# Re-scheduling of the layernorm prologue: normalisation of tiles 6 and 7, their transposes and evacuations, and the first products

A Trainium2 kernel in raw Bass for eight cores, reviewed for correctness before it was run.

## The reference

~~~python
import numpy as np
import jax
import jax.numpy as jnp
def _softmax(x, axis=-1):
    return jax.nn.softmax(x, axis=axis)
def _gelu(x):
    return jax.nn.gelu(x, approximate=True)
def _silu(x):
    return jax.nn.silu(x)
def _sigmoid(x):
    return jax.nn.sigmoid(x)
def _layernorm(x, axis=-1, eps=1e-5):
    m = jnp.mean(x, axis=axis, keepdims=True)
    v = jnp.var(x, axis=axis, keepdims=True)
    return (x - m) / jnp.sqrt(v + eps)
def _scatter_add(tgt, idx, src, axis=0):
    return tgt.at[idx].add(src)
def _segment_sum(src, seg, n):
    return jax.ops.segment_sum(src, seg, n)
kernel_name = 'mk_prb_d1_jaxref_2048_968005'
def setup_inputs(seed: int = 0):
    np.random.seed(seed)
    _w = jnp.asarray
    def _L0_attn_setup():
        import jax, jax.numpy as jnp
        import numpy as np
        HIDDEN = 2048
        INTER = 4096
        KCONV = 4096
        DT_RANK = 128
        SSM_N = 16
        B_SZ, SEQ = (2, 4096)
        key = jax.random.key(seed)
        ks = jax.random.split(key, 8)
        s = 0.02
        return {'hidden_states': jax.random.normal(ks[0], (B_SZ, SEQ, HIDDEN), jnp.float32), 'W_in': jax.random.normal(ks[1], (2 * INTER, HIDDEN), jnp.float32) * s, 'conv_w': jax.random.normal(ks[2], (INTER, KCONV), jnp.float32) * s, 'W_x': jax.random.normal(ks[3], (DT_RANK + 2 * SSM_N, INTER), jnp.float32) * s, 'W_dt': jax.random.normal(ks[4], (INTER, DT_RANK), jnp.float32) * s, 'b_dt': jax.random.normal(ks[5], (INTER,), jnp.float32) * s, 'D': jnp.ones((INTER,), jnp.float32), 'W_out': jax.random.normal(ks[6], (HIDDEN, INTER), jnp.float32) * s}
    _L0_attn_in = _L0_attn_setup()
    def _L0_ffn_setup():
        import jax, jax.numpy as jnp
        import numpy as np
        B, P = (32, 256)
        DIMS = [2048, 4096, 4096, 2048]
        key = jax.random.key(seed)
        ks = jax.random.split(key, 7)
        def lin(k, fan_out, fan_in):
            s = 1.0 / np.sqrt(fan_in)
            return jax.random.uniform(k, (fan_out, fan_in), jnp.float32, -s, s)
        return {'classifier_input': jax.random.normal(ks[0], (B, P, DIMS[0]), jnp.float32), 'W1': lin(ks[1], DIMS[1], DIMS[0]), 'b1': jax.random.uniform(ks[2], (DIMS[1],), jnp.float32, -0.02, 0.02), 'W2': lin(ks[3], DIMS[2], DIMS[1]), 'b2': jax.random.uniform(ks[4], (DIMS[2],), jnp.float32, -0.02, 0.02), 'W3': lin(ks[5], DIMS[3], DIMS[2]), 'b3': jax.random.uniform(ks[6], (DIMS[3],), jnp.float32, -0.02, 0.02)}
    _L0_ffn_in = _L0_ffn_setup()
    _d = {
        "L0_attn_hidden_states": _L0_attn_in["hidden_states"],
        "L0_attn_W_in": _L0_attn_in["W_in"],
        "L0_attn_conv_w": _L0_attn_in["conv_w"],
        "L0_attn_W_x": _L0_attn_in["W_x"],
        "L0_attn_W_dt": _L0_attn_in["W_dt"],
        "L0_attn_b_dt": _L0_attn_in["b_dt"],
        "L0_attn_D": _L0_attn_in["D"],
        "L0_attn_W_out": _L0_attn_in["W_out"],
        "L0_ffn_W1": _L0_ffn_in["W1"],
        "L0_ffn_b1": _L0_ffn_in["b1"],
        "L0_ffn_W2": _L0_ffn_in["W2"],
        "L0_ffn_b2": _L0_ffn_in["b2"],
        "L0_ffn_W3": _L0_ffn_in["W3"],
        "L0_ffn_b3": _L0_ffn_in["b3"],
    }
    _x0 = _d["L0_attn_hidden_states"]
    _d["L0_attn_hidden_states"] = jax.random.normal(jax.random.fold_in(jax.random.key(seed), 1), (1, 8192, 2048), dtype=_x0.dtype)
    del _x0
    return _d
def reference(L0_attn_hidden_states, L0_attn_W_in, L0_attn_conv_w, L0_attn_W_x, L0_attn_W_dt, L0_attn_b_dt, L0_attn_D, L0_attn_W_out, L0_ffn_W1, L0_ffn_b1, L0_ffn_W2, L0_ffn_b2, L0_ffn_W3, L0_ffn_b3):
    def _L0_attn_ref(hidden_states, W_in, conv_w, W_x, W_dt, b_dt, D, W_out):
        import jax, jax.numpy as jnp
        import numpy as np
        HIDDEN = 2048
        INTER = 4096
        KCONV = 4096
        DT_RANK = 128
        SSM_N = 16
        B_SZ, SEQ = (2, 4096)
        xz = jnp.einsum('bsh,ih->bsi', hidden_states, W_in)
        x, z = jnp.split(xz, 2, axis=-1)
        x = jnp.einsum('bsk,ik->bsi', x, conv_w)
        x_proj = jnp.einsum('bsi,pi->bsp', x, W_x)
        delta_raw = x_proj[..., :DT_RANK]
        B = x_proj[..., DT_RANK:DT_RANK + SSM_N]
        C = x_proj[..., DT_RANK + SSM_N:]
        delta = jax.nn.softplus(jnp.einsum('bsr,ir->bsi', delta_raw, W_dt))
        y = x * D
        z = jax.nn.silu(z)
        return jnp.einsum('bsi,hi->bsh', y * z, W_out)
    def _L0_ffn_ref(classifier_input, W1, b1, W2, b2, W3, b3):
        import jax, jax.numpy as jnp
        import numpy as np
        B, P = (32, 256)
        DIMS = [2048, 4096, 4096, 2048]
        x = classifier_input
        x = jax.nn.relu(jnp.einsum('bpd,hd->bph', x, W1) + b1)
        x = jax.nn.relu(jnp.einsum('bpd,hd->bph', x, W2) + b2)
        out = jnp.einsum('bpd,od->bpo', x, W3) + b3
        return out
    x = L0_attn_hidden_states
    xn = _layernorm(x, axis=-1)
    x = x + _L0_attn_ref(xn, L0_attn_W_in, L0_attn_conv_w, L0_attn_W_x, L0_attn_W_dt, L0_attn_b_dt, L0_attn_D, L0_attn_W_out) + _L0_ffn_ref(xn, L0_ffn_W1, L0_ffn_b1, L0_ffn_W2, L0_ffn_b2, L0_ffn_W3, L0_ffn_b3)
    return x
~~~

## The kernel before

This version passed the check below.

~~~python
import numpy as np
import ml_dtypes
from contextlib import ExitStack
import concourse.bass as bass
import concourse.mybir as mybir
from concourse.bass_utils import run_bass_kernel_spmd
F32 = mybir.dt.float32
F16 = mybir.dt.float16
BF16 = mybir.dt.bfloat16
AF = mybir.ActivationFunctionType
ALU = mybir.AluOpType
HID = 2048
INTER = 4096
SEQ = 8192
N_CORES = 8
TC = SEQ // N_CORES
NT = TC // 128
TH = 512
NPAIR = 16
NCH = 4
CW = 256
NRING = 7
BLK = {"11": 0, "22": 1, "12": 2, "21": 3}
FM = [
    dict(w="WX", nk=8, kind="copy", dst="X1S", src=None),
    dict(w="WZ", nk=8, kind="silu", dst="ZS", src=None),
    dict(w="W1", nk=8, kind="relu", bcol=0, dst="H1S", src=None),
    dict(w="WC", nk=16, kind="gate", dst="GS", src="X1S"),
    dict(w="W2", nk=16, kind="relu", bcol=32, dst="H2S", src="H1S"),
]
TM = [
    dict(w="WO", src="GS"),
    dict(w="W3", src="H2S"),
]
class Ctr:
    def __init__(self, name):
        self.name = name
        self.v = 0
        self.h = None
class Line:
    def __init__(self):
        self.ops = []
        self.met = {}
    def need(self, *toks):
        for t in toks:
            if t is None:
                continue
            c, v = t
            if self.met.get(c, 0) < v:
                self.met[c] = v
                self.ops.append(lambda e, c=c, v=v: e.wait_ge(c.h, v))
    def do(self, fn, c=None, n=1):
        if c is None:
            self.ops.append(fn)
            return None
        c.v += n
        self.ops.append(lambda e: fn(e).then_inc(c.h, n))
        return (c, c.v)
def build_program():
    nc = bass.Bass("TRN2", target_bir_lowering=False)
    dram = {}
    def din(name, shape, dt):
        dram[name] = nc.dram_tensor(name, shape, dt, kind="ExternalInput")
    din("X", [TC, HID], F32)
    for st in FM:
        din(st["w"], [128, NPAIR * 4 * st["nk"] * 128], F16)
    for st in TM:
        din(st["w"], [128, NCH * 4 * 16 * CW], F16)
    din("CONST", [128, 97], F32)
    din("IDH", [128, 128], BF16)
    din("BB3", [128, HID], F32)
    dram["OUT"] = nc.dram_tensor("OUT", [TC, HID], F32, kind="ExternalOutput")
    for name in ("X1S", "ZS", "H1S", "GS", "H2S"):
        dram[name] = nc.dram_tensor(name, [128, 4 * 16 * TH], BF16, kind="Internal")
    sp, pool, pe, dve, act = Line(), Line(), Line(), Line(), Line()
    ctrs = []
    def ctr(name):
        c = Ctr(name)
        ctrs.append(c)
        return c
    c_pe, c_act, c_dve, c_pool = ctr("pe"), ctr("act"), ctr("dve"), ctr("pool")
    c_wr = [ctr(f"wr{i}") for i in range(12)]
    c_wo = [ctr(f"wo{i}") for i in range(9)]
    c_xl = [ctr(f"xl{i}") for i in range(NT)]
    c_k = [ctr(f"k{i}") for i in range(2)]
    c_st = [ctr(f"st{i}") for i in range(3)]
    c_zl = [ctr(f"zl{i}") for i in range(3)]
    c_fl = [ctr(f"fl{i}") for i in range(7)]
    c_hl = [ctr(f"hl{i}") for i in range(4)]
    c_bx = [ctr(f"bx{i}") for i in range(2)]
    c_b3 = ctr("b3")
    c_rs = [ctr(f"rs{i}") for i in range(NRING)]
    with ExitStack() as ctx:
        def sb(name, cols, dt):
            return ctx.enter_context(nc.sbuf_tensor(name, [128, cols], dt))
        sF = sb("sF", 7 * 8192, BF16)
        sW = sb("sW", 9 * 4096, F16)
        sM = sb("sM", 5120, F32)
        sST = sb("sST", NT * 32, F32)
        sCN = sb("sCN", 97, F32)
        sID = sb("sID", 128, BF16)
        ps = [ctx.enter_context(nc.psum_tensor(f"ps{b}", [128, 512], F32)) for b in range(8)]
        for c in ctrs:
            c.h = ctx.enter_context(nc.semaphore(c.name))
        def f_at(slot, dt=BF16, lo=0, n=8192):
            ap = sF[:, slot * 8192 + lo:slot * 8192 + lo + n]
            return ap if dt == BF16 else ap.bitcast(dt)
        def f_f32(slot, half):
            return sF[:, slot * 8192 + half * 4096:slot * 8192 + (half + 1) * 4096].bitcast(F32)
        def e_buf(i):
            return sM[:, i * 512:(i + 1) * 512]
        def fbuf(i):
            return sM[:, 1024 + i * 512:1024 + (i + 1) * 512]
        def stg(i, q=None):
            ap = sM[:, 2048 + i * 1024:2048 + (i + 1) * 1024].bitcast(BF16)
            return ap if q is None else ap[:, q * 512:(q + 1) * 512]
        def ring(i):
            return sM[:, 1024 + i * 512:1024 + (i + 1) * 512]
        def b3_at(half):
            c0 = 1024 + NRING * 512 + half * CW
            return sM[:, c0:c0 + CW].unsqueeze(1).broadcast_to([128, 2, CW])
        def by_tiles(ap):
            return ap.rearrange("p (b i) -> p b i", b=2)
        tk_cn = act.do(lambda e: e.dma_start(sCN[:], dram["CONST"][:]), c_k[0], 16)
        tk_id = act.do(lambda e: e.dma_start(sID[:], dram["IDH"][:]), c_k[1], 16)
        def xt(j):
            if j < 6:
                return f_f32(4 + j // 2, j % 2)
            return sW[:, (j - 2) * 4096:(j - 1) * 4096].bitcast(F32)
        def xtm(j):
            return sM[:, (j % 4) * 1024:(j % 4 + 1) * 1024].bitcast(BF16)
        tk_x = {}
        tk_norm = {}
        def load_x(j):
            tk_x[j] = sp.do(lambda e: e.dma_start(xt(j), dram["X"][j * 128:(j + 1) * 128, :]),
                            c_xl[j], 16)
        pairs = [(si, p) for si in range(len(FM)) for p in range(NPAIR)]
        NG = len(pairs)
        gran = [None] * 18
        tk_wr = {}
        raw_at = {}
        def raw_base(g):
            nk = FM[pairs[g][0]]["nk"]
            return (g % 6) * 4096 if nk == 8 else ((g - 48) % 3) * 8192
        holder = [None] * 12
        next_w = [0]
        def load_ready(upto, ahead):
            while next_w[0] < min(NG, upto + 1 + ahead):
                g = next_w[0]
                n4 = 4 * FM[pairs[g][0]]["nk"] * 128
                places = range(raw_base(g) // 2048, (raw_base(g) + n4) // 2048)
                if any(holder[x] is not None and holder[x] > upto for x in places):
                    return
                load_w(g)
                for x in places:
                    holder[x] = g
                next_w[0] += 1
        def load_w(g):
            si, p = pairs[g]
            st = FM[si]
            nk = st["nk"]
            n = nk * 128
            base = raw_base(g)
            raw_at[g] = base
            g0, gn = base // 2048, 4 * n // 2048
            ci = 2 * (base // 4096)
            toks = [None, None]
            for a in ((1, 0) if g == 0 else (0, 1)):
                sp.need(*[gran[x] for x in range(g0 + a * gn // 2, g0 + (a + 1) * gn // 2)])
                c0 = (p * 4 + 2 * a) * n
                toks[a] = sp.do(
                    lambda e, a=a, c0=c0, base=base, n=n, w=st["w"]:
                    e.dma_start(sW[:, base + 2 * a * n:base + (2 * a + 2) * n],
                                dram[w][:, c0:c0 + 2 * n]),
                    c_wr[ci + a], 16)
            tk_wr[g] = toks
        def w_at(g, m):
            n = FM[pairs[g][0]]["nk"] * 128
            if m in (3, 7, 6, 4):
                c0 = raw_at[g] + {3: 0, 7: 1, 6: 2, 4: 3}[m] * n
            else:
                c0 = 24576 + (g % 2) * 6144 + {5: 0, 2: 1, 1: 2}[m] * 2048
            return c0, n
        tk_w = {}
        def w_op(line, c, out, a, b, sub):
            return line.do(lambda e: e.tensor_tensor(out, a, b, ALU.subtract if sub else ALU.add), c)
        def w_sum(g, m):
            c0, n = w_at(g, m)
            raw = [sW[:, raw_at[g] + i * n:raw_at[g] + (i + 1) * n] for i in range(4)]
            out = sW[:, c0:c0 + n]
            a, b, sub = {5: (0, 1, False), 2: (2, 3, False), 1: (0, 3, False),
                         6: (2, 0, True), 7: (1, 3, True)}[m]
            dve.need(tk_wr[g][0] if m == 5 else None, tk_wr[g][1] if m != 5 else None)
            if m in (5, 2, 1):
                dve.need(gran[c0 // 2048])
            else:
                dve.need(tk_w[(g, {6: 2, 7: 5}[m])], tk_w[(g, 1)])
            tk_w[(g, m)] = w_op(dve, c_dve, out, raw[a], raw[b], sub)
        form = {}
        form_tok = {}
        rawblk = {}
        def f_sum(si, m, out, a, b, sub, dt, nchunk, n, toks):
            got = []
            w = n // nchunk
            for i in range(nchunk):
                dve.need(*toks)
                o, x, y = (v[:, i * w:(i + 1) * w] for v in (out, a, b))
                got.append(w_op(dve, c_dve, o, x, y, sub))
            form[(si, m)] = out
            form_tok[(si, m)] = got
        tk_pe = {}
        def product(key, si, m, bank, g, extra):
            st = FM[si]
            nk = st["nk"]
            c0, _ = w_at(g, m)
            rhs = form[(si, m)]
            ftok = form_tok[(si, m)]
            per = nk // len(ftok)
            if m in (3, 4):
                pe.need(tk_wr[g][0 if m == 3 else 1])
            else:
                pe.need(tk_w[(g, m)])
            pe.need(*extra)
            first = m in (5, 2, 1)
            for k in range(nk):
                if k % per == 0:
                    pe.need(ftok[k // per])
                last = k == nk - 1
                def mm(e, k=k, st0=(first and k == 0), last=last):
                    return e.matmul(ps[bank][:], sW[:, c0 + k * 128:c0 + (k + 1) * 128],
                                    rhs[:, k * TH:(k + 1) * TH], start=st0, stop=last,
                                    skip_group_check=True)
                tk = pe.do(mm, c_pe if last else None)
            tk_pe[key] = tk
        for j in range(NT):
            load_x(j)
        load_ready(-1, 4)
        tk_rstd, tk_evac, bank_tok = {}, {}, {}
        EVB = [4, 5, 6, 7]
        evac_of = {}
        ev_n = [0]
        def stats_dve(j):
            sbase = j * 32
            dve.need(tk_x[j])
            for q in range(4):
                t = dve.do(lambda e, q=q: e.bn_stats(sST[:, sbase + q * 6:sbase + q * 6 + 6],
                                                     xt(j)[:, q * 512:(q + 1) * 512]), c_dve)
            dve.need(t)
            return dve.do(lambda e: e.bn_aggr(sST[:, sbase + 24:sbase + 26],
                                              sST[:, sbase:sbase + 24]), c_dve)
        def rstd_act(j, tok):
            sbase = j * 32
            act.need(tok, tk_cn)
            t = act.do(lambda e: e.activation(sST[:, sbase + 26:sbase + 27], sST[:, sbase + 25:sbase + 26],
                                              AF.Ln, bias=sCN[:, 96:97], scale=1.0), c_act)
            act.need(t)
            tk_rstd[j] = act.do(lambda e: e.activation(sST[:, sbase + 27:sbase + 28],
                                                       sST[:, sbase + 26:sbase + 27],
                                                       AF.Exp, bias=0.0, scale=-0.5), c_act)
        def norm(j, line, c):
            sbase = j * 32
            line.need(tk_rstd[j], tk_x[j])
            if j >= 4:
                line.need(tk_tr[j - 4])
            tk_norm[j] = line.do(lambda e: e.tensor_scalar(
                xtm(j), xt(j), sST[:, sbase + 24:sbase + 25], sST[:, sbase + 27:sbase + 28],
                ALU.subtract, ALU.mult), c)
        def negmean_dve(j):
            sbase = j * 32
            dve.need(tok_a[j])
            tk_neg[j] = dve.do(lambda e: e.tensor_scalar(
                sST[:, sbase + 29:sbase + 30], sST[:, sbase + 24:sbase + 25], -1.0, None, ALU.mult), c_dve)
        def nmr_act(j):
            sbase = j * 32
            act.need(tk_rstd[j], tk_neg[j])
            tk_nmr[j] = act.do(lambda e: e.activation(
                sST[:, sbase + 28:sbase + 29], sST[:, sbase + 29:sbase + 30], AF.Copy, bias=0.0,
                scale=sST[:, sbase + 27:sbase + 28]), c_act)
        def norm_act(j):
            sbase = j * 32
            act.need(tk_nmr[j], tk_x[j])
            if j >= 4:
                act.need(tk_tr[j - 4])
            tk_norm[j] = act.do(lambda e: e.activation(
                xtm(j), xt(j), AF.Identity, bias=sST[:, sbase + 28:sbase + 29],
                scale=sST[:, sbase + 27:sbase + 28]), c_act)
        tok_a = {}
        tk_nmr = {}
        tk_neg = {}
        tk_tr = {}
        tr_tok = {}
        def transposes(j):
            pe.need(tk_norm[j], tk_id)
            for q in ((0, 1) if j < 4 else (1, 0)):
                b = EVB[ev_n[0] % 4]
                pe.need(bank_tok.get(b))
                view = ps[b][:].bitcast(BF16)
                for kk in range(8):
                    k = q * 8 + kk
                    tok = pe.do(lambda e, k=k, kk=kk, view=view: e.transpose(
                        view[:, kk * 128:(kk + 1) * 128],
                        xtm(j)[:, k * 128:(k + 1) * 128], sID[:]), c_pe if kk == 7 else None)
                tr_tok[(j, q)] = (b, tok)
                ev_n[0] += 1
            tk_tr[j] = tok
        XN = {"22": (0, 0), "11": (0, 4096), "12": (2, 0), "21": (2, 4096)}
        def evac_tr(j, q, line):
            b, tok = tr_tok[(j, q)]
            blk = f"{q + 1}{j // 4 + 1}"
            s, lo = XN[blk]
            dst = f_at(s, F16, lo, 4096).rearrange("p (k t) -> p k t", k=8)[:, :, (j % 4) * 128:(j % 4 + 1) * 128]
            src = ps[b][:].bitcast(BF16).rearrange("p (k t) -> p k t", k=8)
            if line is dve:
                dve.need(tok)
                t = dve.do(lambda e: e.tensor_copy(dst, src), c_dve)
            else:
                act.need(tok)
                t = act.do(lambda e: e.activation(dst, src, AF.Copy, bias=0.0, scale=1.0), c_act)
            bank_tok[b] = evac_of[(j, q)] = t
            tk_evac.setdefault(blk, []).append(t)
        xn = {b: f_at(s, F16, lo, 4096) for b, (s, lo) in XN.items()}
        OUT1, OUT3, OUT4 = f_at(3, F16, 0, 4096), f_at(1, F16, 0, 4096), f_at(1, F16, 4096, 4096)
        def by_tile(ap, t):
            return ap.rearrange("p (k t) -> p k t", k=8)[:, :, t * 128:(t + 1) * 128]
        def tile_form(m, t):
            out, a, b, sub = {1: (OUT1, "11", "22", False), 3: (OUT3, "12", "22", True)}[m]
            dve.need(evac_of[(t, 0)] if m == 1 else evac_of[(t + 4, 0)], evac_of[(t + 4, 1)])
            tok = w_op(dve, c_dve, by_tile(out, t), by_tile(xn[a], t), by_tile(xn[b], t), sub)
            form[(0, m)], form_tok[(0, m)] = out, [tok]
        def S(j):
            tok_a[j] = stats_dve(j)
        def N(j):
            norm(j, dve, c_dve)
        def N_act(j):
            nmr_act(j)
            norm_act(j)
        def R(j):
            rstd_act(j, tok_a[j])
        def E(j, q, line=act):
            evac_tr(j, q, line)
        S(0)
        R(0)
        S(1)
        R(1)
        N(0)
        transposes(0)
        S(2)
        negmean_dve(2)
        N(1)
        transposes(1)
        E(0, 0)
        E(0, 1)
        R(2)
        N_act(2)
        transposes(2)
        S(3)
        R(3)
        E(1, 0)
        E(1, 1)
        S(4)
        negmean_dve(4)
        N(3)
        transposes(3)
        R(4)
        N_act(4)
        S(5)
        E(2, 0)
        E(2, 1)
        transposes(4)
        R(5)
        E(3, 0)
        E(3, 1)
        S(6)
        N(5)
        transposes(5)
        R(6)
        E(4, 1)
        E(4, 0)
        S(7)
        N(6)
        E(5, 1)
        R(7)
        E(5, 0, dve)
        transposes(6)
        w_sum(0, 2)
        for si in range(3):
            form[(si, 2)], form_tok[(si, 2)] = xn["11"], [tk_evac["11"][-1]]
        product((0, 2), 0, 2, 1, 0, [])
        N(7)
        transposes(7)
        E(6, 1)
        E(7, 1)
        gran[8] = gran[9] = tk_norm[6]
        gran[10] = gran[11] = tk_norm[7]
        load_ready(-1, 5)
        w_sum(0, 5)
        w_sum(1, 2)
        E(6, 0, dve)
        w_sum(1, 5)
        for si in range(3):
            form[(si, 5)], form_tok[(si, 5)] = xn["22"], [tk_evac["22"][-1]]
        E(7, 0, dve)
        for t in range(4):
            tile_form(1, t)
        w_sum(0, 1)
        product((0, 5), 0, 5, 0, 0, [])
        product((1, 2), 0, 2, 4, 1, [bank_tok[4]])
        product((1, 5), 0, 5, 3, 1, [])
        for t in range(4):
            tile_form(3, t)
        def early_forms():
            f_sum(0, 4, OUT4, xn["21"], xn["11"], True, F16, 2, 4096, [tk_evac["21"][-1], tk_evac["11"][-1]])
        def late_forms():
            f_sum(0, 6, xn["12"], xn["12"], xn["11"], False, F16, 2, 4096,
                  [form_tok[(0, 3)][-1], tk_evac["12"][-1]])
            f_sum(0, 7, xn["21"], xn["21"], xn["22"], False, F16, 2, 4096, [form_tok[(0, 4)][-1]])
            for si in (1, 2):
                for m in (1, 3, 4, 6, 7):
                    form[(si, m)], form_tok[(si, m)] = form[(0, m)], form_tok[(0, m)]
        tk_xc = {}
        def x_copy(j):
            rows = slice(j * 128, (j + 1) * 128)
            tk_xc[j] = act.do(lambda e: e.dma_start(dram["OUT"][rows, :], dram["X"][rows, :]), c_bx[j % 2], 16)
        tk_s2, tk_d, tk_e, tk_c22, tk_c11 = {}, {}, {}, {}, {}
        tk_o = {}
        tk_store = {}
        tk_z = {}
        stored = {}
        bank_a, bank_b, bank_c = {}, {}, {}
        def banks(g):
            s = g % 2
            return 3 * s, 3 * s + 1, 3 * s + 2
        def snap_b(g):
            _, b, _ = banks(g)
            act.need(tk_pe[(g, 2)], tk_c11.get(g - 2), tk_o.get((g - 2, "11")), tk_c22.get(g - 2))
            tk_s2[g] = act.do(lambda e: e.activation(e_buf(g % 2), ps[b][:], AF.Copy, bias=0.0, scale=1.0), c_act)
        def make_d(g):
            a, _, _ = banks(g)
            dve.need(tk_s2[g], tk_pe[(g, 5)])
            tk_d[g] = dve.do(lambda e: e.tensor_tensor(e_buf(g % 2), ps[a][:], e_buf(g % 2), ALU.add), c_dve)
        def make_e(g):
            _, _, c = banks(g)
            dve.need(tk_d[g], tk_pe[(g, 1)])
            tk_e[g] = dve.do(lambda e: e.tensor_tensor(e_buf(g % 2), ps[c][:], e_buf(g % 2), ALU.subtract), c_dve)
        def bias_of(st, p, half):
            col = st["bcol"] + half * 16 + p
            return sCN[:, col:col + 1]
        def d_of(p, half):
            return sCN[:, 64 + half * 16 + p:65 + half * 16 + p]
        def free_stage(line, g):
            line.need(tk_store.get(g - 3))
        def emit_final(g, blk, src, tok):
            si, p = pairs[g]
            st = FM[si]
            half = int(blk[0]) - 1
            dst = stg(g % 3, BLK[blk])
            kind = st["kind"]
            if kind == "gate":
                dve.need(tok, tk_z[g])
                tk_o[(g, blk)] = dve.do(lambda e: e.scalar_tensor_tensor(
                    dst, src, d_of(p, half), dst, ALU.mult, ALU.mult), c_dve)
                return
            act.need(tok)
            free_stage(act, g)
            if kind == "copy":
                fn = lambda e: e.activation(dst, src, AF.Copy, bias=0.0, scale=1.0)
            elif kind == "silu":
                fn = lambda e: e.activation(dst, src, AF.Silu, bias=0.0, scale=1.0)
            else:
                fn = lambda e: e.activation(dst, src, AF.Relu, bias=bias_of(st, p, half), scale=1.0)
            tk_o[(g, blk)] = act.do(fn, c_act)
        def close(g, m):
            a, b, _ = banks(g)
            si, p = pairs[g]
            direct = FM[si]["kind"] == "copy"
            blk = "22" if m == 6 else "11"
            bank = a if m == 6 else b
            dve.need(tk_pe[(g, m)], tk_e[g])
            if direct:
                free_stage(dve, g)
                out = stg(g % 3, BLK[blk])
            elif m == 6:
                dve.need(tk_o.get((g - 2, "22")))
                out = fbuf(g % 2)
            else:
                out = e_buf(g % 2)
            t = dve.do(lambda e: e.tensor_tensor(out, ps[bank][:], e_buf(g % 2), ALU.add), c_dve)
            (tk_c22 if m == 6 else tk_c11)[g] = t
            if direct:
                tk_o[(g, blk)] = t
            else:
                emit_final(g, blk, out, t)
        def store_pair(g):
            si, p = pairs[g]
            d = dram[FM[si]["dst"]][:, :].rearrange("p (b k t) -> p b k t", b=4, k=16)[:, :, p, :]
            pool.need(*[tk_o[(g, b)] for b in BLK])
            tk_store[g] = pool.do(
                lambda e: e.dma_start(d, stg(g % 3).rearrange("p (b t) -> p b t", b=4)), c_st[g % 3], 16)
            stored[FM[si]["dst"]] = [tk_store[x] for x in range(max(0, g - 2), g + 1)]
        def load_z(g):
            si, p = pairs[g]
            s = dram["ZS"][:, :].rearrange("p (b k t) -> p b k t", b=4, k=16)[:, :, p, :]
            pool.need(tk_store.get(g - 3), *stored["ZS"])
            tk_z[g] = pool.do(
                lambda e: e.dma_start(stg(g % 3).rearrange("p (b t) -> p b t", b=4), s), c_zl[g % 3], 16)
        SLOT = {3: {5: 4, 2: 5, 1: 0, 6: 6, 7: 3, 3: 1, 4: 2}}
        def follow(cur):
            return {5: cur[5], 2: cur[2], 1: cur[1], 6: cur[3], 7: cur[4], 3: cur[6], 4: cur[7]}
        for s in (4, 5, 6):
            SLOT[s] = follow(SLOT[s - 1])
        SRC = {3: "X1S", 4: "H1S", 5: "GS", 6: "H2S"}
        LAND = {"22": 5, "11": 2, "12": 6, "21": 7}
        tk_raw = {}
        def load_blk(s, blk, toks, q=pool):
            slot = SLOT[s][LAND[blk]]
            c = c_fl[slot] if q is pool else c_hl[BLK[blk]]
            q.need(*toks)
            q.need(*stored[SRC[s]])
            o = BLK[blk] * 8192
            tk_raw[(s, blk)] = q.do(lambda e: e.dma_start(f_at(slot), dram[SRC[s]][:, o:o + 8192]),
                                       c, 16)
        def new_forms(s, m, toks=()):
            def at(x):
                return f_at(SLOT[s][LAND[x]])
            if m in (5, 2):
                blk = {5: "22", 2: "11"}[m]
                form[(s, m)], form_tok[(s, m)] = at(blk), [tk_raw[(s, blk)]]
                return
            a, b, sub = {1: ("11", "22", False), 3: ("12", "22", True), 4: ("21", "11", True),
                         6: ("12", "11", False), 7: ("21", "22", False)}[m]
            need = [tk_raw[(s, a)], tk_raw[(s, b)], *toks]
            if m == 6:
                need.append(form_tok[(s, 3)][-1])
            if m == 7:
                need.append(form_tok[(s, 4)][-1])
            f_sum(s, m, f_at(SLOT[s][m]), at(a), at(b), sub, BF16, 4, 8192, need)
        def phase_a(g, between=None):
            si, _ = pairs[g]
            a, b, c = banks(g)
            if g > 1:
                product((g, 5), si, 5, a, g, [tk_c22.get(g - 2)])
                product((g, 2), si, 2, b, g, [tk_c11.get(g - 2), tk_s2.get(g - 2)])
            if between is not None:
                phase_c(between)
            product((g, 1), si, 1, c, g, [tk_e.get(g - 2)])
            n = FM[si]["nk"] * 128
            for m in (5, 2, 1):
                gran[w_at(g, m)[0] // 2048] = tk_pe[(g, m)]
        def phase_b(g):
            si, _ = pairs[g]
            a, b, _ = banks(g)
            product((g, 3), si, 3, a, g, [tk_d[g]])
            product((g, 4), si, 4, b, g, [tk_s2[g]])
        def phase_c(g):
            si, _ = pairs[g]
            a, b, _ = banks(g)
            product((g, 6), si, 6, a, g, [tk_o[(g, "12")]])
            product((g, 7), si, 7, b, g, [tk_o[(g, "21")]])
            n4 = 4 * FM[si]["nk"] * 128
            for x in range(raw_at[g] // 2048, (raw_at[g] + n4) // 2048):
                gran[x] = tk_pe[(g, 7)]
        def is_last(g):
            return g + 1 == NG or pairs[g + 1][0] != pairs[g][0]
        out_first = {}
        for g in range(NG):
            si, p = pairs[g]
            st = FM[si]
            kind = st["kind"]
            s_next = si + 1
            first = p == 0 and si >= 3
            if first:
                phase_a(g, between=g - 1)
                snap_b(g)
                if si == 3:
                    new_forms(si, 3, [tk_pe[(g - 1, 4)]])
                w_sum(g + 1, 5)
                w_sum(g + 1, 2)
                make_d(g)
                close(g - 1, 6)
                if si != 3:
                    new_forms(si, 3, [tk_pe[(g - 1, 6)]])
                close(g - 1, 7)
                new_forms(si, 4, [tk_pe[(g - 1, 7)]])
                make_e(g)
                w_sum(g + 1, 1)
                w_sum(g, 6)
                w_sum(g, 7)
                new_forms(si, 6)
            else:
                if g == 1:
                    pe.need(*[bank_tok[x] for x in EVB])
                phase_a(g)
                if g > 0:
                    phase_c(g - 1)
                snap_b(g)
                if 0 < g < NG - 1:
                    w_sum(g + 1, 5)
                    w_sum(g + 1, 2)
                make_d(g)
                if g == 0:
                    early_forms()
                if g + 1 < NG:
                    w_sum(g + 1, 1)
                make_e(g)
                w_sum(g, 6)
                w_sum(g, 7)
                if g == 0:
                    late_forms()
                if g > 0:
                    close(g - 1, 6)
                    close(g - 1, 7)
            phase_b(g)
            a, b, _ = banks(g)
            emit_final(g, "12", ps[a][:], tk_pe[(g, 3)])
            emit_final(g, "21", ps[b][:], tk_pe[(g, 4)])
            if first:
                new_forms(si, 7)
            load_ready(g - 1, 6)
            last = is_last(g)
            tail = last and si >= 2
            if tail and si >= 3:
                load_blk(s_next, "22", [tk_pe[(g, 5)]])
                load_blk(s_next, "11", [tk_pe[(g, 2)]])
            if tail and si == 2:
                load_blk(s_next, "21", [tk_pe[(g, 1)]])
            if g > 0:
                store_pair(g - 1)
            if tail and si >= 3:
                load_blk(s_next, "12", [tk_pe[(g, 3)]])
                load_blk(s_next, "21", [tk_pe[(g, 4)]])
            if si == 2 and p == 8:
                bg = [tk_norm[j] for j in range(6)]
                load_blk(3, "22", bg)
                load_blk(3, "11", bg)
                load_blk(3, "12", bg)
            if si == 4 and p % 2 == 0 and p < 16:
                x_copy(p // 2)
            if g + 1 < NG and FM[pairs[g + 1][0]]["kind"] == "gate":
                load_z(g + 1)
            if tail:
                new_forms(s_next, 5)
                new_forms(s_next, 2)
                if g + 1 < NG:
                    new_forms(s_next, 1, [tk_pe[(g, 1)]] if si >= 3 else [tk_pe[(g, 5)], tk_pe[(g, 2)]])
        L = NG - 1
        def slot_toks(i):
            return [gran[2 * i], gran[2 * i + 1]]
        base_of = {g: raw_at[g] // 4096 for g in (L - 2, L - 1, L)}
        order = [base_of[L - 2], base_of[L - 2] + 1, base_of[L - 1], base_of[L - 1] + 1, 6, 7, 8]
        late = [base_of[L], base_of[L] + 1]
        wslot = {}
        wtok = {}
        wfree = {}
        def o_at(i):
            return sW[:, i * 4096:(i + 1) * 4096]
        def o_load(si, c, key, slot):
            a, b = int(key[0]) - 1, int(key[1]) - 1
            c0 = ((c * 2 + a) * 2 + b) * 4096
            sp.need(*wfree[slot])
            wslot[(si, c, key)] = slot
            wtok[(si, c, key)] = sp.do(
                lambda e: e.dma_start(o_at(slot), dram[TM[si]["w"]][:, c0:c0 + 4096]), c_wo[slot], 16)
        def o_sum(si, c, m, slot=None):
            x, y, sub = {5: ("11", "12", False), 2: ("21", "22", False), 1: ("11", "22", False),
                         6: ("21", "11", True), 7: ("12", "22", True)}[m]
            ax, ay = o_at(wslot[(si, c, x)]), o_at(wslot[(si, c, y)])
            toks = [wtok[(si, c, x)], wtok[(si, c, y)]]
            if slot is None:
                slot = wslot[(si, c, x)]
                toks += [wtok[(si, c, {6: 2, 7: 5}[m])][-1], wtok[(si, c, 1)][-1]]
            else:
                toks += wfree[slot]
            out = o_at(slot)
            wslot[(si, c, m)] = slot
            got = []
            for i in range(2):
                dve.need(*toks)
                got.append(w_op(dve, c_dve, out[:, i * 2048:(i + 1) * 2048], ax[:, i * 2048:(i + 1) * 2048],
                                ay[:, i * 2048:(i + 1) * 2048], sub))
            wtok[(si, c, m)] = got
        a_l, b_l, c_l = banks(L)
        a_k, b_k, c_k = banks(L - 1)
        OB = {"A": [6, 7], "B": [a_k, b_k], "C": [c_k, c_l]}
        ob_tok = {6: [], 7: [], a_k: [tk_c22[L - 1]], b_k: [tk_c11[L - 1]], c_k: [tk_e[L - 1]], c_l: [tk_e[L]]}
        e_start = []
        def o_product(si, c, m, extra):
            s = 5 + si
            bs = OB[{5: "A", 3: "A", 6: "A", 2: "B", 4: "B", 7: "B", 1: "C"}[m]]
            key = {3: "11", 4: "22"}.get(m, m)
            w = o_at(wslot[(si, c, key)])
            wt = wtok[(si, c, key)]
            wts = wt if isinstance(wt, list) else [wt]
            lhs = form[(s, m)]
            ftok = form_tok[(s, m)]
            per = 16 // len(ftok)
            wper = 16 // len(wts)
            for u in range(2):
                pe.need(*extra(u))
                for tp in (2 * u, 2 * u + 1):
                    lo = (tp % 2) * CW
                    for k in range(16):
                        if tp == 0 and k % per == 0:
                            pe.need(ftok[k // per])
                        if tp == 0 and k % wper == 0:
                            pe.need(wts[k // wper])
                        last = k == 15
                        start = m in (5, 2, 1) and k == 0 and tp % 2 == 0
                        def mm(e, tp=tp, k=k, start=start, last=last, bank=bs[u], lo=lo):
                            return e.matmul(ps[bank][:, lo:lo + CW],
                                            lhs[:, k * TH + tp * 128:k * TH + (tp + 1) * 128],
                                            w[:, k * CW:(k + 1) * CW], start=start, stop=last,
                                            skip_group_check=True)
                        t = pe.do(mm, c_pe if last and tp % 2 == 1 else None)
                tk_pe[("o", si, c, m, u)] = t
            wfree[wslot[(si, c, key)]] = [t]
        ot = {}
        items = [(si, c, m, u) for si in range(2) for c in range(NCH) for m in (3, 4, 6, 7) for u in range(2)]
        tk_ro, tk_rst = {}, {}
        def place(name, si, c, m, u):
            ih, th = {3: (0, 1), 4: (1, 0), 6: (1, 1), 7: (0, 0)}[m]
            r0 = th * 512 + u * 256
            c0 = ih * 1024 + c * CW
            return dram[name][r0:r0 + 256, c0:c0 + CW].rearrange("(b p) i -> p b i", b=2)
        def r_store(n):
            si, c, m, u = items[n]
            i = n % NRING
            pool.need(tk_ro[n], tk_rst.get(n - 32))
            if n == 0:
                pool.need(tk_xc[6], tk_xc[7])
            dst = place("OUT", si, c, m, u)
            tk_rst[n] = pool.do(lambda e: e.dma_start(dst, ring(i).rearrange("p (b i) -> p b i", b=2),
                                                      accum_op=ALU.add), c_rs[i], 16)
        def o_snap(si, c, u):
            act.need(tk_pe[("o", si, c, 2, u)], ot.get(("c11", u)))
            if (si, c) == (0, 0):
                act.need(*e_start)
            ot[("s2", u)] = act.do(lambda e: e.activation(e_buf(u), ps[OB["B"][u]][:], AF.Copy,
                                                          bias=0.0, scale=1.0), c_act)
        def o_d(si, c, u):
            dve.need(ot[("s2", u)], tk_pe[("o", si, c, 5, u)])
            ot[("d", u)] = dve.do(lambda e: e.tensor_tensor(e_buf(u), ps[OB["A"][u]][:], e_buf(u), ALU.add), c_dve)
        def o_e(si, c, u):
            dve.need(ot[("d", u)], tk_pe[("o", si, c, 1, u)])
            ot[("e", u)] = dve.do(lambda e: e.tensor_tensor(e_buf(u), ps[OB["C"][u]][:], e_buf(u),
                                                            ALU.subtract), c_dve)
        def ring_free(line, n):
            if n < NRING:
                line.need(*e_start, *[tk_store[x] for x in (L, L - 1, L - 2)])
            else:
                line.need(tk_rst[n - NRING])
        b3_used = []
        tk_b3 = {}
        def b3_load(c):
            sp.need(*(b3_used[-1:] or [*e_start, *[tk_store[x] for x in (L, L - 1, L - 2)]]))
            c0 = 1024 + NRING * 512
            src = dram["BB3"][:, :].rearrange("p (h n i) -> p h n i", h=2, n=NCH)[:, :, c, :]
            tk_b3[c] = sp.do(lambda e: e.dma_start(sM[:, c0:c0 + 2 * CW].rearrange("p (h i) -> p h i", h=2), src),
                             c_b3, 16)
        def o_close(n):
            si, c, m, u = items[n]
            r = ring(n % NRING)
            bank = ps[OB["A" if m in (3, 6) else "B"][u]][:]
            tok = tk_pe[("o", si, c, m, u)]
            half = {3: 0, 4: 1, 6: 1, 7: 0}[m]
            if m in (3, 4) and si == 0:
                act.need(tok)
                ring_free(act, n)
                tk_ro[n] = act.do(lambda e: e.activation(r, bank, AF.Copy, bias=0.0, scale=1.0), c_act)
                return
            if m in (3, 4):
                dve.need(tok, tk_b3[c])
                ring_free(dve, n)
                tk_ro[n] = dve.do(lambda e: e.tensor_tensor(by_tiles(r), by_tiles(bank), b3_at(half), ALU.add), c_dve)
                return
            base, bt = e_buf(u), ot[("e", u)]
            if si == 1:
                if m == 6:
                    ring_free(dve, n)
                base = r if m == 6 else e_buf(u)
                dve.need(ot[("e", u)], tk_b3[c], ot.get(("c22", u)) if m == 7 else None)
                bt = dve.do(lambda e: e.tensor_tensor(by_tiles(base), by_tiles(e_buf(u)), b3_at(half), ALU.add), c_dve)
                b3_used.append(bt)
            dve.need(tok, bt)
            ring_free(dve, n)
            tk_ro[n] = dve.do(lambda e: e.tensor_tensor(r, bank, base, ALU.add), c_dve)
            ot[({6: "c22", 7: "c11"}[m], u)] = tk_ro[n]
        for i in range(9):
            wfree[i] = [t for t in slot_toks(i) if t is not None]
        def o_prepare(si, c, slots, then=lambda key: None):
            for key, s in zip(("11", "12", "21", "22"), slots[:4]):
                o_load(si, c, key, s)
                then(key)
            return slots[4:7]
        chunks = [(si, c) for si in range(2) for c in range(NCH)]
        sum_slots = {}
        def refresh(slots):
            for s in slots:
                wfree[s] = [t for t in slot_toks(s) if t is not None]
        refresh(order)
        sum_slots[0] = o_prepare(0, 0, order)
        o_sum(0, 0, 5, sum_slots[0][0])
        new_forms(5, 1, [tk_pe[(L, 1)]])
        o_sum(0, 0, 2, sum_slots[0][1])
        o_sum(0, 0, 1, sum_slots[0][2])
        def finish_pairs():
            phase_c(L)
            close(L, 6)
            new_forms(5, 3, [tk_pe[(L, 6)]])
            close(L, 7)
            store_pair(L)
            refresh(late)
            e_start.extend(t for g in (L - 1, L) for t in (tk_c22[g], tk_c11[g], tk_o[(g, "22")], tk_o[(g, "11")]))
        def phase_oa(x):
            si, c = chunks[x]
            def free_of(which, key):
                return lambda u: ob_tok[OB[which][u]] if x == 0 else [ot[(key, u)]]
            o_product(si, c, 5, free_of("A", "c22"))
            o_product(si, c, 2, free_of("B", "c11"))
            if x == 0:
                finish_pairs()
            o_product(si, c, 1, free_of("C", "e"))
        def close_items(x, which):
            for i in which:
                o_close(8 * x + i)
                r_store(8 * x + i)
        for x, (si, c) in enumerate(chunks):
            s = 5 + si
            n0 = 8 * x
            phase_oa(x)
            if si == 1:
                b3_load(c)
            for u in range(2):
                o_snap(si, c, u)
                o_d(si, c, u)
            if x == 0:
                new_forms(5, 4, [tk_pe[(L, 7)]])
            for u in range(2):
                o_e(si, c, u)
            if c == 0:
                new_forms(s, 6)
            o_sum(si, c, 6)
            o_product(si, c, 3, lambda u: [ot[("d", u)]])
            o_product(si, c, 4, lambda u: [ot[("s2", u)]])
            nxt = x + 1 < len(chunks)
            switch = c == NCH - 1 and si == 0
            if nxt:
                mine = [wslot[(si, c, k)] for k in (5, 2, 1, "11", "22")]
                if x == 0:
                    spare = late
                slots = spare + mine
                after = {}
                if switch:
                    after = {"12": ("22", 5), "21": ("11", 2)}
                sum_slots[x + 1] = o_prepare(*chunks[x + 1], slots, lambda key: [
                    load_blk(6, blk, [tk_pe[("o", si, c, m, 1)]], sp) for blk, m in [after[key]]] if key in after else None)
                if switch:
                    load_blk(6, "12", [tk_pe[("o", si, c, 3, 1)]], sp)
                    load_blk(6, "21", [tk_pe[("o", si, c, 4, 1)]], sp)
            if c == 0:
                close_items(x, (0, 1))
                o_sum(si, c, 7)
                new_forms(s, 7)
                close_items(x, (2, 3))
            else:
                o_sum(si, c, 7)
                close_items(x, (0, 1, 2, 3))
            if switch:
                new_forms(6, 5)
                new_forms(6, 2)
                new_forms(6, 1, [tk_pe[("o", si, c, 1, 1)]])
            if nxt:
                o_sum(*chunks[x + 1], 5, sum_slots[x + 1][0])
            o_product(si, c, 6, lambda u: [tk_ro[n0 + u]])
            o_product(si, c, 7, lambda u: [tk_ro[n0 + 2 + u]])
            spare = [wslot[(si, c, 6)], wslot[(si, c, 7)]]
            close_items(x, (4, 5))
            if nxt:
                o_sum(*chunks[x + 1], 2, sum_slots[x + 1][1])
            close_items(x, (6, 7))
            if switch:
                new_forms(6, 3, [tk_pe[("o", si, c, 6, 1)]])
            if nxt:
                o_sum(*chunks[x + 1], 1, sum_slots[x + 1][2])
            if switch:
                new_forms(6, 4, [tk_pe[("o", si, c, 7, 1)]])
        for n in range(len(items) - NRING, len(items)):
            pool.need(tk_rst[n])
        block = ctx.enter_context(nc.Block())
        @block.sync
        def _(e):
            for fn in sp.ops:
                fn(e)
        @block.gpsimd
        def _(e):
            for fn in pool.ops:
                fn(e)
        @block.tensor
        def _(e):
            for fn in pe.ops:
                fn(e)
        @block.vector
        def _(e):
            for fn in dve.ops:
                fn(e)
        @block.scalar
        def _(e):
            for fn in act.ops:
                fn(e)
    return nc
def _stage_pairs(W, nk):
    return np.ascontiguousarray(
        W.reshape(2, 16, 128, 2, nk, 128).transpose(5, 1, 0, 3, 4, 2).reshape(128, 16 * 4 * nk * 128)
    ).astype(np.float16)
def _stage_chunks(W):
    return np.ascontiguousarray(
        W.reshape(2, NCH, CW, 2, 16, 128).transpose(5, 1, 0, 3, 4, 2).reshape(128, NCH * 4 * 16 * CW)
    ).astype(np.float16)
def kernel(**inputs):
    X = np.asarray(inputs["L0_attn_hidden_states"], np.float32).reshape(SEQ, HID)
    W_in = np.asarray(inputs["L0_attn_W_in"], np.float32)
    conv_w = np.asarray(inputs["L0_attn_conv_w"], np.float32)
    W_out = np.asarray(inputs["L0_attn_W_out"], np.float32)
    D = np.asarray(inputs["L0_attn_D"], np.float32)
    W1 = np.asarray(inputs["L0_ffn_W1"], np.float32)
    b1 = np.asarray(inputs["L0_ffn_b1"], np.float32)
    W2 = np.asarray(inputs["L0_ffn_W2"], np.float32)
    b2 = np.asarray(inputs["L0_ffn_b2"], np.float32)
    W3 = np.asarray(inputs["L0_ffn_W3"], np.float32)
    b3 = np.asarray(inputs["L0_ffn_b3"], np.float32)
    _unused = (inputs["L0_attn_W_x"], inputs["L0_attn_W_dt"],
               inputs["L0_attn_b_dt"])
    del _unused
    consts = np.zeros((128, 97), np.float32)
    consts[:, 96] = 1e-5
    consts[:, 0:32] = b1.reshape(32, 128).T
    consts[:, 32:64] = b2.reshape(32, 128).T
    consts[:, 64:96] = D.reshape(32, 128).T
    shared = {
        "WX": _stage_pairs(W_in[:INTER], 8), "WZ": _stage_pairs(W_in[INTER:], 8),
        "W1": _stage_pairs(W1, 8), "WC": _stage_pairs(conv_w, 16), "W2": _stage_pairs(W2, 16),
        "WO": _stage_chunks(W_out), "W3": _stage_chunks(W3),
        "CONST": consts, "IDH": np.eye(128, dtype=np.float32).astype(ml_dtypes.bfloat16),
        "BB3": np.ascontiguousarray(np.broadcast_to(b3, (128, HID))),
    }
    nc = build_program()
    in_maps = []
    for c in range(N_CORES):
        in_maps.append({"X": np.ascontiguousarray(X[c * TC:(c + 1) * TC]), **shared})
    res = run_bass_kernel_spmd(nc, in_maps, core_ids=list(range(N_CORES)))
    out = np.concatenate([np.asarray(r["OUT"]) for r in res.results], axis=0)
    return out.reshape(1, SEQ, HID).astype(np.float32)
~~~

## The change

The prologue normalises eight token tiles, transposes them through PSUM banks 4 to 7 and evacuates them into the blocks that feed the first products. The change moves tile 6's normalisation from the Vector engine to the Scalar engine. It splits tile 7's normalisation into two column halves, so that its transposes can start after the first half. Transposes, evacuations, weight sums and the first product are re-ordered so that TensorE reaches the last transposes sooner and the Vector engine has less on the critical path.

~~~diff
--- before.py
+++ after.py
@@ -264,8 +264,17 @@
                 line.need(tk_tr[j - 4])
             tk_norm[j] = line.do(lambda e: e.tensor_scalar(
                 xtm(j), xt(j), sST[:, sbase + 24:sbase + 25], sST[:, sbase + 27:sbase + 28],
                 ALU.subtract, ALU.mult), c)
+        def norm_halves(j):
+            sbase = j * 32
+            for q in (1, 0):
+                dve.need(tk_rstd[j], tk_x[j], tk_tr[j - 4])
+                tk_norm[j] = dve.do(lambda e, q=q: e.tensor_scalar(
+                    xtm(j)[:, q * 1024:(q + 1) * 1024], xt(j)[:, q * 1024:(q + 1) * 1024],
+                    sST[:, sbase + 24:sbase + 25], sST[:, sbase + 27:sbase + 28],
+                    ALU.subtract, ALU.mult), c_dve)
+                tk_half[(j, q)] = tk_norm[j]
         def negmean_dve(j):
             sbase = j * 32
             dve.need(tok_a[j])
             tk_neg[j] = dve.do(lambda e: e.tensor_scalar(
@@ -286,13 +295,15 @@
                 scale=sST[:, sbase + 27:sbase + 28]), c_act)
         tok_a = {}
         tk_nmr = {}
         tk_neg = {}
+        tk_half = {}
         tk_tr = {}
         tr_tok = {}
         def transposes(j):
-            pe.need(tk_norm[j], tk_id)
+            pe.need(tk_id)
             for q in ((0, 1) if j < 4 else (1, 0)):
+                pe.need(tk_half.get((j, q), tk_norm[j]))
                 b = EVB[ev_n[0] % 4]
                 pe.need(bank_tok.get(b))
                 view = ps[b][:].bitcast(BF16)
                 for kk in range(8):
@@ -370,40 +381,40 @@
         R(5)
         E(3, 0)
         E(3, 1)
         S(6)
+        negmean_dve(6)
         N(5)
         transposes(5)
         R(6)
+        N_act(6)
+        S(7)
+        transposes(6)
         E(4, 1)
+        R(7)
         E(4, 0)
-        S(7)
-        N(6)
         E(5, 1)
-        R(7)
+        w_sum(0, 2)
         E(5, 0, dve)
-        transposes(6)
-        w_sum(0, 2)
-        for si in range(3):
-            form[(si, 2)], form_tok[(si, 2)] = xn["11"], [tk_evac["11"][-1]]
-        product((0, 2), 0, 2, 1, 0, [])
-        N(7)
+        norm_halves(7)
         transposes(7)
         E(6, 1)
         E(7, 1)
         gran[8] = gran[9] = tk_norm[6]
         gran[10] = gran[11] = tk_norm[7]
         load_ready(-1, 5)
         w_sum(0, 5)
+        E(6, 0, dve)
+        for si in range(3):
+            form[(si, 2)], form_tok[(si, 2)] = xn["11"], [tk_evac["11"][-1]]
+            form[(si, 5)], form_tok[(si, 5)] = xn["22"], [tk_evac["22"][-1]]
         w_sum(1, 2)
-        E(6, 0, dve)
         w_sum(1, 5)
-        for si in range(3):
-            form[(si, 5)], form_tok[(si, 5)] = xn["22"], [tk_evac["22"][-1]]
         E(7, 0, dve)
         for t in range(4):
             tile_form(1, t)
         w_sum(0, 1)
+        product((0, 2), 0, 2, 1, 0, [])
         product((0, 5), 0, 5, 0, 0, [])
         product((1, 2), 0, 2, 4, 1, [bank_tok[4]])
         product((1, 5), 0, 5, 3, 1, [])
         for t in range(4):
~~~

## The check

The check is the build for the chip, then a run in the instruction-level simulator with its race detector on. The run must end, and the outputs must be finite and agree with the reference within bounds. The ways it can end:

A. it passes
B. a data race: two accesses to the same memory (SBUF, PSUM or DRAM) that nothing orders, a PSUM bank conflict among them
C. a semaphore race: a wait that different increments can meet, or an increment or clear that is not ordered with a wait and can change what the wait sees
D. deadlock or hang: instructions wait on each other for ever, whether the build finds the cycle, the simulator stops, or the run times out
E. NaN or inf turns up in an output or on the way
F. wrong values: finite, but they differ from the reference by more than the check allows
G. a read of memory that was never written or still holds another tile's data, or an access out of bounds
H. the build refuses the kernel: no space, an operand or instruction that the hardware rules do not allow, or a check of the builder such as low-precision accumulation
I. the chip stops the program with an error

## The review, before the run

**PSUM banks 4 to 7 (highest risk).** `transposes(j)` takes `b = EVB[ev_n[0] % 4]` and protects it with `pe.need(bank_tok.get(b))`. That token is looked up when the Python call runs. It covers only evacuations whose `evac_tr` call has already set `bank_tok[b]`. Each tile uses two banks, so a bank returns after two tiles:

- Tile 4 takes counts 8 and 9: q=1 in bank 4, q=0 in bank 5.
- Tile 5 takes counts 10 and 11: banks 6 and 7.
- Tile 6 takes counts 12 and 13: q=1 in bank 4, q=0 in bank 5.
- Tile 7 takes counts 14 and 15: banks 6 and 7.

Therefore `E(4, 1)` and `E(4, 0)` must be recorded before `transposes(6)`. The old order did that. The new order is `R(6)`, `N_act(6)`, `S(7)`, `transposes(6)`, `E(4, 1)`, `R(7)`, `E(4, 0)`. At the call, `bank_tok[4]` and `bank_tok[5]` still hold the tokens of `E(2, 0)` and `E(2, 1)`.

Another edge could still save it, so the remaining waits were checked. TensorE also waits for `tk_half.get((j, q), tk_norm[j])`, which for j=6 is the Scalar engine's `norm_act(6)`. `E(4, 1)` stands immediately after that instruction on the Scalar queue, so its increment is one higher than the value TensorE waits for. `tk_id` is older. `E(4, 1)` itself waits only for tile 4's transposes. Nothing orders tile 6's transposes after tile 4's evacuation.

Both become ready when `norm_act(6)` completes. ACT reads all 1024 bf16 elements of bank 4, which at 1.2 GHz is roughly a microsecond. TensorE meanwhile starts eight transposes into the same 2 KiB. This is an unordered write against a read in one bank. The Trainium skill's PSUM page says such an overlap of two engines on one bank and quadrant is a collision error with wrong data.

Bank 5 is worse. `E(4, 0)` also waits behind `R(7)`, so tile 6's q=0 data can replace tile 4's before it is read.

**Tile 7's banks.** `transposes(7)` comes after `E(5, 1)` and `E(5, 0, dve)`, so banks 6 and 7 carry correct tokens.

**Tile 6 on ACT.** `negmean_dve(6)` waits for `tok_a[6]`. `nmr_act` waits for `tk_rstd` and `tk_neg`. `norm_act` waits for `tk_nmr`, `tk_x` and `tk_tr[2]`, the last reader of that `xtm` slot. Safe.

**Tile 7 halves.** Both halves wait for `tk_tr[3]`. The q=1 half covers columns 1024 to 2047, exactly k=8..15 of the q=1 transposes. `tk_norm[7]` is the later half. Safe.

**Reuse of sW.** `gran[8..9]` takes tile 6's ACT token, and that token follows the tile's statistics transitively. `gran[10..11]` takes tile 7's last half. Loads for g=4 and g=5 are ordered.

**Forms and products.** Block "11" ends with `E(3, 0)` and "22" with `E(7, 1)`; both are recorded before the forms are set. `product((0, 2), ...)` now follows the transposes and writes bank 1. Products into bank 4 wait for `bank_tok[4]`, by then `E(6, 1)`. Safe.

**Staging over `xtm`.** `snap_b(0)` waits for a product that TensorE issues after all transposes. Safe.

**Deadlock and counts.** Every wait names an increment already issued in construction order, so there is no cycle. Counters are per engine or per DMA slot and only grow.

**Numerics, shapes and build.** The (x − mean)·rstd and x·rstd − mean·rstd forms are both already used. Half slices are in range and dtypes are unchanged.

The least trusted place is `transposes(6)` ahead of `E(4, 1)` and `E(4, 0)`. Wrong values would follow too, but the race detector should report first.

A 3%, B 90%, C 1%, D 1%, E 1%, F 3%, G 0.5%, H 0.3%, I 0.2%.

Forecast: B.

## The result

The version failed with a data race.

~~~text
PsumBankConflict: PSUM bank conflict (core 0): PE WRITE(ps4) and the earlier Activation READ(ps4) both use PSUM bank 4, partitions 0-31, and nothing orders them: the earlier instruction is Activation instruction #31 and engine PE is only synchronized with Activation instructions through #30. Two engines may not access one 2048-byte PSUM bank within the same 32-partition quadrant at the same time, reads included and whether or not their bytes overlap (here partitions 0-127 on Activation and 0-127 on PE): the bank is one single-ported RAM per partition and the hardware does not arbitrate. On trn2 the NEFF runs to completion and NRT reports TRAINIUM_NC_ERROR_TYPE_PSUM_COLLISION (NRT_EXEC_COMPLETED_WITH_ERR, code 1004), a colliding read can return corrupted data and a colliding Activation or DVE write is mostly dropped; measured for every pairing of a PE write, an Activation read or write and a DVE read or write in one block, clean across quadrants and across banks. Order the two with a semaphore wait, or put them on different banks. (neuron-cc's scheduler fences such pairs, in a pass concourse does not run; Tile serializes the accesses to each PSUM bank.)
Prior Instruction I-13829 : ACT Activation out=[dt.float16@sF_set:[[57344, 128], [512, 8], [1, 128]]] in=[dt.bfloat16@ps4_set:[[1024, 128], [1, 1024]], 0, 1, 0] func=ActivationFunctionType.Copy  update:S[act]++1
Current Instruction I-912 :  PE Matmult out=[dt.bfloat16@ps4_set:[[1024, 128], [1, 128]]] in=[dt.bfloat16@sID_set:[[128, 128], [1, 128]], dt.bfloat16@sM_set+5120:[[10240, 128], [1, 128]]] start_tensor_calc=True stop_tensor_calc=True is_transpose=True tile_size=(128, 128) tile_position=(0, 0) 
~~~

## The repair

A later version passed the same check. Against the failing version:

~~~diff
--- before.py
+++ after.py
@@ -388,10 +388,10 @@
         R(6)
         N_act(6)
         S(7)
-        transposes(6)
         E(4, 1)
         R(7)
         E(4, 0)
+        transposes(6)
         E(5, 1)
         w_sum(0, 2)
         E(5, 0, dve)
~~~

## Which parts matter

Each of these was run through the same check:

- only the part of the repair at lines 395 to 395 (from `E(5, 1)`) of the failing version: failed with a data race, as before

## Why

**The fault.** `transposes(j)` guards each PSUM bank with `pe.need(bank_tok.get(b))`. That looks up the token when the Python call runs, so only evacuations already recorded by `evac_tr` count. The change places `transposes(6)` after `S(7)` and before `E(4, 1)`, `R(7)` and `E(4, 0)`.

**Which bank.** Each tile takes two banks through `EVB[ev_n[0] % 4]`. Tile 4 takes counts 8 and 9: q=1 in bank 4 and q=0 in bank 5. Tile 5 takes banks 6 and 7. Tile 6 takes counts 12 and 13, so it uses banks 4 and 5 again. When `transposes(6)` is called, `bank_tok[4]` still holds the token of `E(2, 0)` and `bank_tok[5]` that of `E(2, 1)`. Tile 4's evacuations do not exist yet.

**The tool's two instructions match this.**

- The PE instruction reads `sM_set+5120`. `xtm(j)` starts at (j % 4) × 2048 bf16 elements, so 5120 = 2 × 2048 + 1024. That is the transpose of k=8 for a tile with j % 4 = 2. Tile 2 put its q=1 half in bank 5, so a q=1 half in `ps4` belongs to tile 6.
- The Activation writes the start of `sF` as float16 from `ps4`. That address is block "22", first tile, which is `E(4, 1)`.

**The numbers 30 and 31.** ACT first issues two DMAs. The `c_act` increments that follow are:

- R(0) and R(1): up to 4
- E(0,0) and E(0,1): up to 6
- R(2) and N_act(2): up to 10
- R(3), E(1,0) and E(1,1): up to 14
- R(4) and N_act(4): up to 18
- E(2,0) and E(2,1): up to 20
- R(5), E(3,0) and E(3,1): up to 24
- R(6) and N_act(6): up to 28
- E(4,1): 29

With the two DMAs counted, `norm_act(6)` is #30 and `E(4, 1)` is #31. The newest Activation token that TensorE waits for is `tk_norm[6]`, value 28, through `pe.need(tk_half.get((j, q), tk_norm[j]))`. So TensorE is synchronised through #30, one instruction short.

`E(4, 1)` waits only for tile 4's transposes. It stands right behind `norm_act(6)` on ACT's queue, and TensorE's write of bank 4 waits for `norm_act(6)` but not for `E(4, 1)`, so the two can overlap.

**The repair.** It moves `transposes(6)` below `E(4, 0)`. No other TensorE work is recorded in between, and `transposes` emits only on TensorE. Every engine's instruction order and the bank assignment therefore stay the same; only the waits change. `bank_tok[4]` is now `E(4, 1)`, value 29. `bank_tok[5]` is `E(4, 0)`, value 32, after R(7) takes 30 and 31. These are real waits on the readers, so the repair cures the fault.

**The parts.** Inserting the call before `E(5, 1)` without deleting the earlier one still failed with a data race. The early call remains there, with its stale tokens. Deleting alone was not run; by the code, `E(6, 1)` would then find no `tr_tok[(6, 1)]`. Both halves make up one move and both are needed. `norm_halves(7)`, the new order of weight sums and the later first product stayed in the passing version, so they are not the cause.

**Not settled.** The report names bank 4 only. By the code, bank 5 had the same gap between `E(4, 0)` and tile 6's q=0 transposes, but no message shows it. Whether the outputs would have been wrong is not shown, and the partial run's own message is not printed.

## On a chip

Yes, it can do harm. The Trainium skill's PSUM page reports that a TensorE write overlapping a ScalarE read in one bank and quadrant raises `PSUM_COLLISION` (status 1004) and that the colliding read mostly gets wrong data; the tool message gives the same error and says that such a read can return corrupted data. Whether the two overlap in a given run depends on timing, but here the read stands right behind `norm_act(6)` on ACT's queue and the write waits for that same instruction and for TensorE's own earlier work.

## The review in hindsight

The review named the fault and chose the right letter. Two steps decided it. The first was counting banks: tile 6 returns to banks 4 and 5, and "At the call, `bank_tok[4]` and `bank_tok[5]` still hold the tokens of `E(2, 0)` and `E(2, 1)`." The second was testing whether another wait could cover the gap: "its increment is one higher than the value TensorE waits for." The tool's #31 against #30 is exactly that difference.

Two claims go further than the run. "Wrong values would follow too" was not tested. "Bank 5 is worse" follows from the code as a missing order, but the run reported only bank 4. No run shown tells whether tile 4's data there would have been replaced before it was read.

## What to carry to other kernels

Where a builder looks up a "last user" token while the program is being recorded, the position of the call decides which reader the wait covers. Moving a producer's call above the call of the buffer's last reader drops the wait on that reader, even if no engine's instruction order changes. After such a move, count the rotating banks, list the token each wait would hold at that point, and compare it with the increment of the buffer's actual last reader. A wait on a neighbouring instruction of the reader's engine does not help if the reader comes after it.
